# A change to a kernel

A Trainium2 kernel in raw Bass. Each change is traced through the code before it is run; then its result is given, and at the end why.

## The inputs

The reference program's inputs, by name, type and shape:

~~~text
x: float32 [1250, 1024]
src: int32 [40000]
dst: int32 [40000]
L0_gnn_W: float32 [1024, 1024]
L0_gnn_b: float32 [1024]
L0_ffn_Wm: float32 [1024, 1024]
L0_ffn_bm: float32 [1024]
L0_ffn_expert_emb: float32 [128, 16]
L0_ffn_W1: float32 [16, 128, 64]
L0_ffn_b1: float32 [16, 64]
L0_ffn_W2: float32 [16, 64, 128]
L0_ffn_b2: float32 [16, 128]
L0_ffn_Wo: float32 [1024, 1024]
L0_ffn_bo: float32 [1024]
L1_gnn_W: float32 [1024, 1024]
L1_gnn_a: float32 [1, 2048]
L1_ffn_router_w: float32 [1024, 8]
L1_ffn_w1: float32 [1024, 512]
L1_ffn_b1: float32 [512]
L1_ffn_w2: float32 [512, 1024]
L1_ffn_b2: float32 [1024]
L2_gnn_W: float32 [1024, 1024]
L2_gnn_b: float32 [1024]
L2_ffn_W_in: float32 [1024, 512]
L2_ffn_b_in: float32 [512]
L2_ffn_W_out: float32 [512, 1024]
L2_ffn_b_out: float32 [1024]
L3_gnn_rms_w: float32 [1024]
L3_gnn_W_down: float32 [1024, 256]
L3_gnn_Wl: float32 [256, 256]
L3_gnn_Wr: float32 [256, 256]
L3_gnn_att: float32 [4, 64]
L3_gnn_W_up: float32 [256, 1024]
L3_ffn_sg_w: float32 [256, 1024]
L3_ffn_su_w: float32 [256, 1024]
L3_ffn_sd_w: float32 [1024, 256]
L3_ffn_router_w: float32 [8, 1024]
L3_ffn_routing_bias: float32 [8]
L3_ffn_wg: float32 [8, 256, 1024]
L3_ffn_wu: float32 [8, 256, 1024]
L3_ffn_wd: float32 [8, 1024, 256]
~~~

## The kernel

This version passes the check below. Parts that the changes do not touch are left out, as marked.

~~~python
from contextlib import ExitStack
import concourse.bass as bass
from concourse import mybir
F32 = mybir.dt.float32
F16 = mybir.dt.float16
BF16 = mybir.dt.bfloat16
U16 = mybir.dt.uint16
I32 = mybir.dt.int32
ALU = mybir.AluOpType
ACT = mybir.ActivationFunctionType
AX_X = mybir.AxisListType.X
RMAX = bass.bass_isa.ReduceOp.max
P = 128
# ... lines 14 to 16 left out
DIM = 1024
# ... lines 18 to 20 left out
T = -(-NODES // P)
NP = T * P
K = DIM // P
LAST = NODES - (T - 1) * P
EP = 125
# ... lines 26 to 28 left out
HALF = 512
THIRD = [(0, 427), (427, 427), (854, 426)]
PART = [(0, 512), (512, 512), (1024, 256)]
# ... lines 32 to 37 left out
SPAN = EDGES // NC
# ... lines 39 to 44 left out
def wait(e, sem, value):
    if isinstance(value, int) and value <= 0:
        return
    e.wait_ge(sem, value)
def pairs(e, n, body, first=2, last=0):
# ... lines 50 to 57 left out
def singles(e, n, body, first=1, last=0):
# ... lines 59 to 65 left out
def program(nc, A, out):
# ... lines 67 to 73 left out
    with ctx:
# ... lines 75 to 78 left out
        def view(region, start, shape, dt):
            n = 1
            for s in shape:
                n *= s
            words = -(-n * SIZE[dt] // 4)
            ap = region[:, start // 4:start // 4 + words]
            if dt is not F32:
                ap = ap.bitcast(dt)[:, 0:n]
            if len(shape) == 2:
                ap = ap.rearrange("p (a b) -> p a b", a=shape[0])
            return ap
# ... lines 90 to 92 left out
        weights = both[:, 0:K * DIM]
# ... lines 94 to 97 left out
        xhat = sb("xhat", [P, DIM], F32)
        work = sb("work", [P, NP], F32)
        bias = sb("bias", [P, NP], F32)
        cols = sb("cols", [P, 3 * K + 4], F32)
# ... lines 102 to 105 left out
        w_h = view(weights, 0, [K, DIM], F16)
        w_l = view(weights, K * DIM * 2, [K, DIM], BF16)
        coef_h = [view(coef, b * NP * 4, [T, P], F16) for b in range(2)]
        coef_l = [view(coef, b * NP * 4 + NP * 2, [T, P], BF16) for b in range(2)]
        row_h = view(work, 0, [NP], F16)
        row_l = view(work, NP * 2, [NP], BF16)
        z = view(work, 0, [T, P], F32)
        hT_h = view(hidden, 0, [K, NP], F16)
        hT_l = view(hidden, K * NP * 2, [K, NP], BF16)
        fT = (view(hidden, 0, [F // P, NP], F16), view(hidden, F // P * NP * 2, [F // P, NP], BF16))
        half_a = (view(weights, 0, [K, F], F16), view(weights, K * DIM * 2, [K, F], BF16))
        half_b = (view(weights, K * F * 2, [F // P, DIM], F16), view(weights, K * DIM * 2 + K * F * 2, [F // P, DIM], BF16))
# ... lines 118 to 120 left out
        b2 = [(view(coef, at, [P], F16), view(coef, at + 256, [P], BF16)) for at in (8704, 9344)]
        emb_f = view(coef, 9216, [16], F32)
        emb = (view(coef, 9856, [2, 32], F16), view(coef, 9984, [2, 32], BF16))
        pick = [view(xhat, q * 2048, [K, P], F16) for q in range(2)]
        N3 = THIRD[0][1]
        hid = [(view(turned, b * K * N3 * 4, [K, N3], F16), view(turned, b * K * N3 * 4 + K * N3 * 2, [K, N3], BF16))
               for b in range(2)]
        at = 2 * K * N3 * 4
# ... lines 129 to 142 stand in the diff
        r_l = view(coef, 512, [T, 8], F32)
        r_e = view(coef, 832, [T, 8], F32)
        r_o = view(coef, 1152, [T, 8], F32)
# ... lines 146 to 155 left out
        nothing = view(hidden, 23552, [HALF], F16)
        dst16 = view(work, 0, [SPAN], F16)
        spans = view(work, 1024, [8], F32)
        spans_i = view(work, 1056, [8], I32)
        visit_f = view(work, 1088, [3], F32)
        visit_i = view(work, 1104, [3], I32)
        numbers = view(work, 1120, [11], I32)
        ident = sb("ident", [P, P], F32)
        ident16 = sb("ident16", [P, P], F16)
# ... lines 165 to 207 left out
        def late(shape, dt):
# ... lines 209 to 331 left out
        before = area("bias", [P], F16)
# ... lines 333 to 336 left out
        tiles_f = area("bias", [8], F32)
        tiles_i = area("bias", [2, 8], I32)
        tiles_end = area("bias", [8], F32)
        slots_before = area("bias", [8], F32)
        tile_no = area("bias", [TILES], F32)
        tile_expert = area("bias", [TILES], F32)
        meta_f = area("bias", [2], F32)
        meta = area("bias", [2 * TILES + 12], I32)
        tile_set = area("top", [2, TILES], F32)
        passed = area("top", [TILES, 8], F16)
        upto_sum = area("top", [8, 8], F32)
# ... lines 348 to 355 stand in the diff
        s_pad = sem("pad_cleared")
        s_edges = sem("edges_loaded")
        s_const = sem("constants_made")
# ... lines 359 to 392 left out
        s_cols = sem("columns_loaded")
        s_small = sem("small_weights_loaded")
        s_up = sem("up_unit_ready")
        s_up_free = sem("up_unit_free")
        s_up_h = sem("up_high_kept")
        s_emb = sem("small_weights_split")
        s_route0 = sem("logits_turn_step")
        s_logit = sem("logits_ready")
        s_lg = sem("logits_shifted")
        s_ex = sem("logits_exponentiated")
        s_gate = sem("gates_step")
        s_gm = sem("last_gates_kept")
# ... lines 405 to 489 left out
        LOADS = [
            ("L0_gnn_W", A["L0_gnn_W"], w_h, w_l, K, DIM, []),
            ("L0_ffn_Wm", A["L0_ffn_Wm"], w_h, w_l, K, DIM, [(s_out, T)]),
# ... lines 493 to 499 stand in the diff
            ("maxima_in", A["L2_ffn_W_inT"], w_max[:, 0:8], "max", F // P, DIM, [(s_upd, 3 * T)]),
            ("maxima_out", A["L2_ffn_W_out"], w_max[:, 8:16], "max", F // P, DIM, []),
            ("L2_gnn_W_a", A["L2_gnn_WT"][0:HALF, :], w_h[:, 0:K // 2, :], w_l[:, 0:K // 2, :], K // 2, DIM, [(s_up, 3 * K + 3 * F // P)]),
            ("L2_gnn_W_b", A["L2_gnn_WT"][HALF:DIM, :], w_h[:, K // 2:K, :], w_l[:, K // 2:K, :], K // 2, DIM, [(s_out, 6 * T)]),
            ("L2_ffn_W_in", A["L2_ffn_W_in"], half_a[0], "row", K, F, [(s_out, 7 * T), (s_wscale, 3)]),
            ("L2_ffn_W_out", A["L2_ffn_W_out"], half_b[0], "col", F // P, DIM, []),
            ("L3_gnn_W_down", A["L3_gnn_W_down"], down[0], down[1], K, HID, [(s_cols, 80)]),
            ("L3_gnn_Wl", A["L3_gnn_Wl"], wlr[0][:, :, 0:HID], wlr[1][:, :, 0:HID], 2, HID, []),
            ("L3_gnn_Wr", A["L3_gnn_Wr"], wlr[0][:, :, HID:2 * HID], wlr[1][:, :, HID:2 * HID], 2, HID, []),
            ("L3_gnn_W_up", A["L3_gnn_W_up"], w_upp[0], w_upp[1], 2, DIM, [(s_up, 3 * K + 6 * F // P)]),
# ... lines 510 to 512 left out
        for name, _, _, _, blocks, columns, _ in LOADS:
            n += blocks * max(1, columns // HALF)
            PARTS[name] = n
        SPLIT = n - sum(l[4] * max(1, l[5] // HALF) for l in LOADS if isinstance(l[3], str))
        def load_weights(e, store, first, end):
# ... lines 518 to 520 left out
            if store:
                wait(e, s_w, n)
            for name, dram, high, low, blocks, columns, free in LOADS[begin:names.index(end) if end else None]:
# ... lines 524 to 530 left out
                def body(h, name=name, n=n, skipped=skipped, high=high, low=low, src=src, width=width, per=per):
                    for b in range(2):
                        k, c = (h, b * width) if per == 2 else (h * 2 + b, 0)
                        m = n + h * 2 + b
                        part = (slice(None), ds(k, 1), slice(c, c + width))
# ... lines 536 to 541 left out
                        elif store and isinstance(low, str):
# ... lines 543 to 548 left out
                            e.tensor_tensor(high[part], flat, magic[:, 0:1].broadcast_to([P, width]), ALU.subtract).then_inc(s_wq, 1)
                            e.wait_ge(s_wq, q + 3)
                            e.sem_inc(s_w, 1)
                        elif store:
                            if name == "L3_gnn_W_down":
                                e.tensor_tensor(flat, flat, cols[:, k:k + 1].broadcast_to([P, width]), ALU.mult).then_inc(s_rms, 1)
                                e.wait_ge(s_rms, k + 1)
                            e.tensor_copy(high[part], flat).then_inc(s_wh, 1)
                            e.wait_ge(s_wh, h * 2 + (b + 1 + skipped))
                            e.tensor_tensor(low[part], flat, high[part], ALU.subtract).then_inc(s_w, 1)
                        else:
                            wait(e, s_w, m - 1)
                            e.dma_start(flat, src[part]).then_inc(s_stage[b], 16)
# ... lines 562 to 564 left out
        def wait_own(e, what, value):
            wait(e, what, value)
            if not isinstance(value, int):
                e.wait_ge(s_const, 1)
# ... lines 569 to 574 left out
        def load_part(e, store, at, src, row, c, high, low):
# ... lines 576 to 578 left out
            if store:
                e.wait_ge(s_stage[b], (nth + 1) * 16)
                e.tensor_copy(high, parts[b]).then_inc(s_wh, 1)
                e.wait_ge(s_wh, at + 1 - GU0 + SPLIT)
                e.tensor_tensor(low, parts[b], high, ALU.subtract).then_inc(s_w, 1)
            else:
                if later in (2, 3):
                    e.wait_ge(s_gu, U3)
                else:
                    e.wait_ge(s_w, at - (1 if later < 2 else 3))
# ... lines 589 to 598 left out
        def load_expert(e, store, n, first=0, end=12):
# ... lines 600 to 648 left out
        def _(sp):
# ... lines 650 to 714 left out
        def _(pool):
# ... lines 716 to 814 left out
        def _(act):
# ... lines 816 to 827 left out
            def keep_turned_high(i, base):
                wait_own(act, s_turned, base + i + 1)
                act.activation(xT_h[:, :, ds(i * P, P)], ps_turn, ACT.Copy).then_inc(s_turn_h, 1)
            def project_scaled(i, j, idx, scale):
                wait_own(act, s_out, idx * T + i + 1)
                act.activation(h_h[:, ds(i), :], ps_out[j], ACT.Copy, scale=scale[:, ds(i)]).then_inc(s_hh, 1)
            for name, at, n in (("L0_ffn_bm", 0, K), ("L0_ffn_b1", K, K), ("L1_ffn_b1", 2 * K, F // P),
                                ("L2_ffn_b_in", 2 * K + F // P, F // P)):
                act.dma_start(cols[:, at:at + n], A[name]).then_inc(s_cols, 16)
            wait_own(act, s_const, 1)
            act.dma_start(number_table, numbers).then_inc(s_visits_out, 16)
            act.dma_start(slot_table.rearrange("(n p) d -> p n d", p=P), xhat[:, :].unsqueeze(1).broadcast_to([P, TILES, DIM])).then_inc(s_visits_out, 16)
# ... lines 840 to 875 left out
            def row_high(w):
                if not (isinstance(w, int) and w == 0):
                    wait_own(act, s_rowt, 2 * w)
                act.activation(row_h, adj[:, ds(w), :], ACT.Copy).then_inc(s_row_h, 1)
            def coef_high(w, j):
# ... lines 881 to 883 left out
                act.activation(coef_h[j], bank[:, 6:8, :].bitcast(F16)[:, :, 0:5 * P], ACT.Copy).then_inc(s_coef_h, 1)
# ... lines 885 to 904 left out
            wait_own(act, s_out, 2 * T)
            act.dma_start(emb_f, A["L0_ffn_expert_emb"]).then_inc(s_small, 16)
# ... lines 907 to 946 stand in the diff
                    a, n = THIRD[c]
                    def gelu(j):
                        u = s * K + j
                        wait_own(act, s_unit, u + 1)
                        if not (first and jj == 0 and j < 3):
                            wait_own(act, s_hid, u - 2)
                        act.activation(unit[(jj * K + j) % 3][:, 0:n], bank[:, j % 2, 0:n], ACT.Gelu, bias=cols[:, K + j:K + j + 1]).then_inc(s_gelu, 1)
                    def high(j):
                        wait_own(act, s_gated, s * K + (j + 1))
                        if j == 0 and not (first and jj < 2):
                            wait_own(act, s_comb_mm, s - 1)
                        act.activation(hid[b][0][:, j, 0:n], unit[(jj * K + j) % 3][:, 0:n], ACT.Copy).then_inc(s_hid_h, 1)
                    gelu(0)
                    for j in range(1, K):
# ... lines 961 to 966 stand in the diff
                a, n = THIRD[c]
# ... lines 968 to 974 stand in the diff
                keep_before(i, 2 * T)
                std_of(i, 2 * T)
# ... lines 977 to 979 left out
            act.dma_start(cols[:, 0:K], A["L3_gnn_rms_w"]).then_inc(s_cols, 16)
            act.dma_start(bias[:, 0:DIM], A["L1_gnn_a"][:, 0:DIM].partition_broadcast(P)).then_inc(s_bias, 16)
            act.dma_start(work[:, 0:DIM], A["L1_gnn_a"][:, DIM:2 * DIM].partition_broadcast(P)).then_inc(s_bias, 16)
            def project1(i, j):
                wait_own(act, s_out, i + (3 * T + 1))
                act.activation(h_h[:, ds(i), :], ps_out[j], ACT.Copy).then_inc(s_hh, 1)
            pairs(act, T, project1)
            wait_own(act, s_al, 2)
            for c, (a, n) in enumerate(THIRD):
                last = act.activation(bias[:, a:a + n], bank[:, 4 + c, 0:n], ACT.Copy)
# ... lines 990 to 992 left out
            def coef1(i):
                wait_own(act, s_z, i + 1)
                act.activation(work[:, :], work[:, :], ACT.Exp, scale=-1.0, bias=shift[:, 0:1]).then_inc(s_ez, 1)
            def coef1_high(i, j):
# ... lines 997 to 999 left out
                act.activation(coef_h[j], z, ACT.Copy).then_inc(s_coef_h, 1)
# ... lines 1001 to 1003 left out
            def gather1(i, j, more=True):
                wait_own(act, s_neg, i + 1)
                act.activation(xhat[:, :], xhat[:, :], ACT.Exp).then_inc(s_eneg, 1)
                wait_own(act, s_eneg, 2 * i + 1)
                act.activation(xhat[:, :], xhat[:, :], ACT.Copy, bias=-1.0).then_inc(s_eneg, 1)
# ... lines 1009 to 1021 left out
            def up1(f):
                for c, (a, n) in enumerate(THIRD):
                    u = f * 3 + c
                    act.wait_ge(s_up, u + (3 * K + 1))
                    act.activation(spacer[:, 2:3], one16[:, 0:1], ACT.Copy)
                    act.activation(up_buf[c][:, 0:n], bank[:, c, 0:n], ACT.Gelu_apprx_tanh, bias=cols[:, ds(f + 2 * K)]).then_inc(s_up_free, 1)
                    wait_own(act, s_up_free, u + (3 * K + 1))
                    act.activation(fT[0][:, ds(f), a:a + n], up_buf[c][:, 0:n], ACT.Copy).then_inc(s_up_h, 1)
# ... lines 1030 to 1042 left out
            act.activation(w_row, bank[:, 7, 0:F], ACT.Copy).then_inc(s_wscale, 1)
            def project2(i, j):
                wait_own(act, s_sum, i + (3 * T + 1))
                act.activation(h_h[:, ds(i), :], ps_out[j], ACT.Copy, scale=dinv_out[:, ds(i)]).then_inc(s_hh, 1)
            wait_own(act, s_dinv, 2)
            pairs(act, T, project2)
            def coef2_high(i, j):
                if not isinstance(i, int) or i >= 2:
                    wait_own(act, s_out, i + (7 * T - 1))
                act.activation(coef_h[j], adj[:, :, ds(i * P, P)], ACT.Copy).then_inc(s_coef_h, 1)
            coef2_high(0, 0)
            def keep_turned(i, base):
                wait_own(act, s_turned, base + i + 1)
                act.activation(xT_f[:, :, ds(i * P, P)], ps_turn, ACT.Copy).then_inc(s_turn, 1)
# ... lines 1057 to 1181 left out
        def _(dve):
# ... lines 1183 to 1246 left out
            def stats(i, base, updated):
# ... lines 1248 to 1251 left out
                dve.bn_stats(bn[:, 1, :], x[:, ds(i), HALF:DIM].rearrange("p a n -> p (a n)")).then_inc(s_bn, 1)
# ... lines 1253 to 1255 left out
            def normalise(i, base):
# ... lines 1257 to 1259 left out
                wait(dve, s_turned, base + i)
                dve.tensor_scalar(xhat[:, :], x[:, ds(i), :], mv[:, 0:1], rstd[:, :], ALU.subtract, ALU.mult).then_inc(s_xhat, 1)
# ... lines 1262 to 1312 left out
                next_norm(i, 0, keep_turned_low)
            pairs(dve, T - 2, gather0)
            gather0(T - 2, 0)
# ... lines 1316 to 1325 stand in the diff
                dve.memset(emb[0], 0.0)
                link(dve.memset(emb[1], 0.0))
                for q in range(2):
                    last = dve.tensor_copy(emb[0][:, q, q * 16:(q + 1) * 16], emb_f)
# ... lines 1330 to 1337 left out
                for q in range(2):
                    last = dve.tensor_tensor(emb[1][:, q, q * 16:(q + 1) * 16], emb_f, emb[0][:, q, q * 16:(q + 1) * 16], ALU.subtract)
                last.then_inc(s_emb, 1)
                for q in range(2):
                    link(dve.tensor_scalar(b2[q][0], b2_f, part_scale[:, q:q + 1], None, ALU.mult))
                    last = dve.scalar_tensor_tensor(b2[q][1], b2_f, part_scale[:, q:q + 1], b2[q][0], ALU.mult, ALU.subtract)
                last.then_inc(s_emb, 1)
# ... lines 1345 to 1355 left out
                return row[:, 0:like.shape[2]].unsqueeze(1).broadcast_to([P, like.shape[1], like.shape[2]])
            def first_largest(v, top, found, best, scratch):
                link(dve.tensor_tensor(scratch, v, spread(top, v), ALU.is_equal))
# ... lines 1359 to 1378 stand in the diff
                link(dve.tensor_reduce(g_z[p], gates_g[p], AX_X, ALU.add))
                dve.reciprocal(g_z[p], g_z[p])
                link(dve.tensor_tensor(gates_g[p], gates_g[p], t_m[p], ALU.mult))
                dve.tensor_tensor(gates_g[p], gates_g[p], spread(g_z[p], lg[p]), ALU.mult).then_inc(s_gate, 1)
            def gates_low(p):
# ... lines 1384 to 1420 stand in the diff
                            dve.wait_ge(s_spread, u + 1)
                            dve.wait_ge(s_gelu, u + 1)
                            dve.tensor_tensor(unit[(jj * K + j) % 3][:, 0:n], unit[(jj * K + j) % 3][:, 0:n], bank[:, 2 + j % 2, 0:n], ALU.mult).then_inc(s_gated, 1)
                        if j > 0:
                            dve.wait_ge(s_hid_h, u)
                            dve.tensor_tensor(hid[b][1][:, j - 1, 0:n], unit[(jj * K + j - 1) % 3][:, 0:n], hid[b][0][:, j - 1, 0:n],
                                              ALU.subtract).then_inc(s_hid, 1)
# ... lines 1428 to 1434 stand in the diff
            def out0(i, j):
                dve.wait_ge(s_out, i + (2 * T + 1))
                dve.tensor_tensor(ps_out[j], ps_out[j], bias[:, 0:DIM], ALU.add).then_inc(s_sum, 1)
# ... lines 1438 to 1443 left out
            def project1(i, j):
# ... lines 1445 to 1447 left out
                dve.scalar_tensor_tensor(xhat[:, :], ps_out[j], 1.0, bias[:, 0:DIM], ALU.mult, ALU.mult, accum_out=al[:, ds(i)])
                dve.scalar_tensor_tensor(spare, ps_out[j], 1.0, work[:, 0:DIM], ALU.mult, ALU.mult, accum_out=ar[:, ds(i)])
# ... lines 1450 to 1465 left out
            def coef1_scores(i):
                wait(dve, s_coef, i + T)
# ... lines 1468 to 1481 left out
            def gather1(i, j, more=True):
# ... lines 1483 to 1489 left out
                dve.tensor_scalar(xhat[:, :], ps_out[j], rstd[:, :], 0.0, ALU.mult, ALU.min).then_inc(s_neg, 1)
# ... lines 1491 to 1493 left out
                dve.scalar_tensor_tensor(ps_out[j], ps_out[j], rstd[:, :], xhat[:, :], ALU.mult, ALU.max).then_inc(s_step1, 1)
# ... lines 1495 to 1508 left out
            def up1(f):
                for c, (a, n) in enumerate(THIRD):
                    dve.wait_ge(s_up_h, f * 3 + (3 * K + c + 1))
# ... lines 1512 to 1518 left out
            dve.wait_ge(s_logit, 2 * T)
# ... lines 1520 to 1689 left out
            def update_state(i, j, back):
# ... lines 1691 to 1699 left out
                for a in range(2):
                    last = dve.scalar_tensor_tensor(state[:, ds(w + a), :], state[:, ds(w + a), :], decay[v][:, a:a + 1], added[v % 2][:, a:a + 1, :],
# ... lines 1702 to 1847 left out
        def _(pe):
# ... lines 1849 to 1878 left out
            def product(to, lhs, rhs, first, last, blocks, terms=((0, 0), (1, 0), (0, 1))):
                mm = None
                for k in range(first, last):
                    for n, (a, b) in enumerate(terms):
                        mm = pe.matmul(to, lhs(k, a), rhs(k, b), start=(k == 0 and n == 0),
                                       stop=(k == blocks - 1 and n == len(terms) - 1))
                return mm
# ... lines 1886 to 1893 left out
            xT = (xT_h, xT_l)
            hT = (hT_h, hT_l)
            wt = (w_h, w_l)
# ... lines 1897 to 1899 left out
            def project_two(parts):
                for k in range(K):
                    pe.wait_ge(s_w, parts - 2 * (K - 1 - k))
                    for i in range(2):
                        for half in range(2):
                            for n, (a, b) in enumerate(((0, 0), (1, 0), (0, 1))):
                                mm = pe.matmul(bank[:, 2 * i + half, :], xT[a][:, k, i * P:(i + 1) * P], wt[b][:, k, half * HALF:(half + 1) * HALF],
                                               start=(k == 0 and n == 0), stop=(k == K - 1 and n == 2))
                        if k == K - 1:
                            mm.then_inc(s_out, 1)
# ... lines 1910 to 1920 left out
            def turn_row(w, low):
# ... lines 1922 to 1924 left out
                else:
                    pe.wait_ge(s_row_h, w + 1)
                    wait(pe, s_coef, w)
                row, dt, idt = (row_l, BF16, identb) if low else (row_h, F16, ident16)
                for s in range(T):
                    to = bank[:, 6 + s // 5, :].bitcast(dt)[:, (s % 5) * P:(s % 5 + 1) * P]
# ... lines 1931 to 1935 left out
            def gathered_counts(i, j, n_low, between, late, after):
                for half in range(2):
                    to, at = bank[:, 2 * j + half, :], slice(half * HALF, (half + 1) * HALF)
# ... lines 1939 to 1972 left out
            def up_unit(f, c, base, lhs, rhs, blocks, terms=((0, 0), (1, 0), (0, 1))):
                a, n = THIRD[c]
                if isinstance(f, int) and f == 0:
                    if base:
                        pe.wait_ge(s_up_free, base)
                else:
                    pe.wait_ge(s_up_free, f * 3 + (base + c - 2))
                product(bank[:, c, 0:n], lhs, lambda k, b: rhs(k, b, slice(a, a + n)), 0, blocks, blocks, terms).then_inc(s_up, 1)
# ... lines 1981 to 2025 stand in the diff
                    wait(pe, s_comb, s - 1)
                pe.wait_ge(s_hid, s * K + (j + 1))
                product(bank[:, 6 + b, 0:n], lambda k, a: w2[a][:, k, :], lambda k, c: hid[b][c][:, k, 0:n], j, j + 1, K + 1)
                if j == K - 1:
                    a0 = THIRD[third][0]
                    product(bank[:, 6 + b, 0:n], lambda k, a: b2[odd][a][:, :], lambda k, c: gT[:, ds(hp), a0:a0 + n].rearrange("p a n -> p (a n)"),
# ... lines 2032 to 2043 stand in the diff
                            pe.wait_ge(s_gelu, u - 1)
                        product(bank[:, j % 2, 0:n], lambda k, p: w1[p][:, j * P:(j + 1) * P],
                                lambda k, p: hT[p][:, ds(head), a:a + n].rearrange("p a n -> p (a n)"), 0, 1, 1).then_inc(s_unit, 1)
                        if not (first and jj == 0 and j < 2):
                            pe.wait_ge(s_gated, u - 1)
                        pe.matmul(bank[:, 2 + j % 2, 0:n], pick[jj // 3][:, j, :], gT[:, ds(hp), a:a + n].rearrange("p a n -> p (a n)"),
                                  start=True, stop=True).then_inc(s_spread, 1)
# ... lines 2051 to 2057 stand in the diff
            pe.wait_ge(s_w, PARTS["L0_ffn_Wo"])
            pe.wait_ge(s_comb, 3 * K)
            pe.wait_ge(s_gelu, 3 * K * K)
            pe.wait_ge(s_gated, 3 * K * K)
            def out0(i, j):
                if not isinstance(i, int) or i >= 2:
                    pe.wait_ge(s_upd, i + (T - 1))
                tile_row(j, lambda k, a: hT[a][:, k, ds(i * P, P)], lambda k, b: wt[b][:, k, :], K, None,
# ... lines 2066 to 2080 left out
            for c, (a, n) in enumerate(THIRD):
                mm = pe.matmul(bank[:, 4 + c, 0:n], ones[:, :], work[:, a:a + n], start=True, stop=True)
            mm.then_inc(s_al, 1)
# ... lines 2084 to 2107 left out
            def route1(t):
                product(bank[:, 7, ds(t * 8, 8)], lambda k, a: xT[a][:, k, ds(t * P, P)], lambda k, b: router[b][:, k, :],
                        0, K, K).then_inc(s_logit, 1)
            singles(pe, T, route1)
            pe.wait_ge(s_w, PARTS["L1_ffn_w2"])
            pe.wait_ge(s_up_free, 3 * K + 3 * F // P)
# ... lines 2114 to 2122 left out
            pe.matmul(bank[:, 7, 0:F], ones[:, :], work[:, 0:F], start=True, stop=True).then_inc(s_wscale, 1)
# ... lines 2124 to 2144 left out
            pe.wait_ge(s_up_free, 3 * K + 3 * F // P)
            for k in range(K):
                pe.wait_ge(s_q_l, k + 1)
                for c, (a, n) in enumerate(THIRD):
                    for b in range(2):
                        mm = pe.matmul(bank[:, c, 0:n], half_a[0][:, k, 0:P], hT[b][:, k, a:a + n], start=(k == 0 and b == 0),
# ... lines 2151 to 2159 left out
            for k in range(F // P):
                pe.wait_ge(s_hq_l, k + 1)
                for i in range(2):
                    for half in range(2):
                        for a in range(2):
                            mm = pe.matmul(bank[:, 2 * i + half, :], fT[a][:, k, i * P:(i + 1) * P], half_b[0][:, k, half * HALF:(half + 1) * HALF],
# ... lines 2166 to 2194 left out
            def attend(i, j, live):
                if live(0):
                    wait(pe, s_lk, visit(i, j, 1))
                    pe.wait_ge(s_rows, count(i, j, 0, 2, 2))
                    for f in range(2):
                        to = bank[:, j % 2 * 2 + f, 0:SPAN]
# ... lines 2201 to 2203 left out
                    for f in range(2):
                        for q in range(CHUNK):
                            to = bank[:, j % 2 * 2 + f, q * EP:(q + 1) * EP]
# ... lines 2207 to 2234 left out
            for k in range(2):
                for t in range(T):
                    at = k * T + t
# ... lines 2238 to 2259 left out
            def gate_up(unit3):
# ... lines 2261 to 2266 left out
                for to, at in ((4, 0), (6, HID)):
                    mm = product(bank[:, to + unit3 % 2, 0:n], lambda k, p: (gu_h, gu_l)[p][:, 1, k, at + f * P:at + (f + 1) * P],
# ... lines 2269 to 2276 left out
            for t in range(1, T):
                mm = pe.matmul(bank[:, 3, t * 8:T * 8], ones16, chosen[:, 0:(T - t) * 8], start=False, stop=t == T - 1)
# ... lines 2279 to 2291 left out
            def expert(i, j, live):
# ... lines 2293 to 2302 left out
                if live(1):
# ... lines 2304 to 2308 left out
                    for half in range(2):
                        mm = product(bank[:, 4 + 2 * b + half, :], lambda k, p: gatedT[b][p][:, k, :],
                                     lambda k, p: (dn_h, dn_l)[p][:, ds(side3), k, half * HALF:(half + 1) * HALF].rearrange("p a n -> p (a n)"), 0, 2, 2)
                    mm.then_inc(s_y, 1)
                if live(0):
                    pe.wait_ge(s_th, tile(i, j, 0, 2, 1))
                    for f in range(2):
                        mm = pe.transpose(bank[:, 2 + j, f * P:(f + 1) * P], gated[j][:, f * P:(f + 1) * P], ident[:, :])
# ... lines 2317 to 2369 left out
~~~

## The check

Each version is built for the chip and then run in the instruction-level simulator with its race detector on. The run must end, and the outputs must be finite and agree with the reference within bounds. A version can fail by a data race, a semaphore race, a deadlock, NaN or inf, wrong values, a read of memory that it has not written, or a refusal by the build. The simulator fills memory that was never written with NaN and refuses most reads of bytes that still belong to an earlier tile.

## Change 1, to the kernel above

~~~diff
--- before.py
+++ after.py
@@ -129,14 +129,20 @@
         gT = view(turned, at, [K // 2, NP], F16)
         up_buf = [view(work, a * 4, [n], F32) for a, n in THIRD]
         unit = [view(work, b * 1712, [N3], F32) for b in range(2)] + [view(turned, at + K // 2 * NP * 2, [N3], F32)]
-        groups = [n // P * K for _, n in PART]
-        lg = [view(work, 0, [n, 16], F32) for n in groups]
-        gate_parts = [view(work, 0, [n, 32], F16) for n in groups]
-        gates_g = [view(work, n * 64, [n, 16], F32) for n in groups]
-        t_m = [view(xhat, 0, [n, 16], F32) for n in groups[0:2]] + [view(work, 2048, [groups[2], 16], F32)]
-        t_c = [view(xhat, 2048, [n, 16], F32) for n in groups[0:2]] + [view(work, 3072, [groups[2], 16], F32)]
-        logits_now = [view(xhat, 2048, [n], F32) for _, n in PART[0:2]] + [view(work, 3072, [PART[2][1]], F32)]
-        g_m, g_z, g_c = ([view(work, at, [n], F32) for n in groups] for at in (4096, 4224, 4352))
+        G = 2 * T
+        G_AT, G_ROWS = (0, 96, 192, 256), (96, 96, 64, 64)
+        route_sets = [(work, 0, xhat, 0), (weights, 0, weights, 5120)]
+        def routed(make):
+            late = make(*route_sets[1])
+            early = make(*route_sets[0])
+            return [early, early, early, late]
+        lg = routed(lambda r, at, g, g_at: view(r, at, [G, 16], F32))
+        gate_parts = routed(lambda r, at, g, g_at: view(r, at, [G, 32], F16))
+        gates_g = routed(lambda r, at, g, g_at: view(r, at + 1280, [G, 16], F32))
+        t_m = routed(lambda r, at, g, g_at: view(r, at + 2560, [G, 16], F32))
+        t_c = routed(lambda r, at, g, g_at: view(r, at + 3840, [G, 16], F32))
+        logits_now = routed(lambda r, at, g, g_at: view(r, at + 2560, [HALF], F32))
+        g_m, g_z, g_c = (routed(lambda r, at, g, g_at, q=q: view(g, g_at + q * 128, [G], F32)) for q in range(3))
         spare = view(coef, 0, [DIM], F32)
         router_f = view(coef, 0, [K, 8], F32)
         router = (view(coef, 256, [K, 8], F16), view(coef, 384, [K, 8], BF16))
@@ -348,8 +354,8 @@
         gate2 = late([2, T], F32)
         route_bias = late([8], F32)
         bank = ctx.enter_context(nc.psum_tensor("bank", [P, 8, HALF], F32))
-        turned_gates = bank[0:64, 4:8, :].rearrange("p a b -> p (a b)").bitcast(F16).rearrange("p (a b) -> p a b", a=K)
-        turned_last = bank[0:64, 2, :].bitcast(F16).rearrange("p (a b) -> p a b", a=K // 2)
+        raw_logits = [(bank[:, 2, :], bank[:, 3, :])] * 3 + [(bank[:, 4, :], bank[:, 5, :])]
+        turned_gates = [bank[0:64, b:b + 2, :].rearrange("p a b -> p (a b)").bitcast(F16)[:, 0:NP] for b in (4, 6, 2, 4)]
         ps_out = [bank[:, 2 * b:2 * b + 2, :].rearrange("p a b -> p (a b)") for b in range(2)]
         ps_turn = bank[:, 4:6, :].rearrange("p a (b c) -> p (a b) c", c=P)
         s_x = sem("x_loaded")
@@ -493,7 +499,7 @@
             ("L0_ffn_W1", A["L0_ffn_W1"], w1[0].rearrange("p (a n) -> p a n", a=1), w1[1].rearrange("p (a n) -> p a n", a=1),
              1, DIM, [(s_out, 2 * T), (s_cnt, 3 * T)]),
             ("L0_ffn_W2", A["L0_ffn_W2"], w2[0], w2[1], K, P, []),
-            ("L0_ffn_Wo", A["L0_ffn_Wo"], w_h, w_l, K, DIM, [(s_up, 3 * K)]),
+            ("L0_ffn_Wo", A["L0_ffn_Wo"], w_h, w_l, K, DIM, [(s_up, 3 * K), (s_gm, 5)]),
             ("L1_gnn_W", A["L1_gnn_W"], w_h, w_l, K, DIM, [(s_out, 3 * T)]),
             ("L1_ffn_w1", A["L1_ffn_w1"], half_a[0], half_a[1], K, F, [(s_out, 4 * T)]),
             ("L1_ffn_w2", A["L1_ffn_w2"], half_b[0], half_b[1], F // P, DIM, []),
@@ -907,40 +913,42 @@
             for group in range(K):
                 act.dma_start(b2_f[group * 16:(group + 1) * 16, :], A["L0_ffn_b2"]).then_inc(s_small, 16)
             wait_own(act, s_cols, 64)
-            def mixed_high(c, f):
+            def mixed_high(f, c):
                 a, n = PART[c]
-                wait_own(act, s_up, c * K + f + 1)
-                act.activation(hT_h[:, f, a:a + n], bank[:, f % 2, 0:n], ACT.Identity, bias=cols[:, f:f + 1]).then_inc(s_up_h, 1)
+                u = f * 3 + c
+                wait_own(act, s_up, u + 1)
+                act.activation(hT_h[:, f, a:a + n], bank[:, u % 2, 0:n], ACT.Identity, bias=cols[:, f:f + 1]).then_inc(s_up_h, 1)
             def keep_logits(p):
                 wait_own(act, s_route0, 2 * p + 1)
-                if p == 2:
-                    wait_own(act, s_gate, 11)
-                act.activation(logits_now[p], bank[:, 2, 0:PART[p][1]], ACT.Copy).then_inc(s_route0, 1)
+                wait_own(act, s_gate, 6 * p - 3)
+                act.activation(logits_now[p][0:64, :], raw_logits[p][0][0:64, :], ACT.Copy)
+                act.activation(logits_now[p][64:96, 0:2 * P], raw_logits[p][0][64:96, 0:2 * P], ACT.Copy).then_inc(s_route0, 1)
             def exponentiate(p):
                 wait_own(act, s_gate, 6 * p + 1)
                 act.activation(gates_g[p], lg[p], ACT.Exp).then_inc(s_gate, 1)
             def gates_high(p):
                 wait_own(act, s_gate, 6 * p + 3)
                 act.activation(gate_parts[p][:, :, 0:16], gates_g[p], ACT.Copy).then_inc(s_gate, 1)
-            for c in range(3):
-                for f in range(K):
-                    mixed_high(c, f)
-                    if c and f == 1:
-                        keep_logits(c - 1)
-                    if c and f == 3:
-                        exponentiate(c - 1)
-                    if c and f == 6:
-                        gates_high(c - 1)
-            keep_logits(2)
+            def keep_gates(p):
+                wait_own(act, s_gate, 6 * p + 6)
+                act.activation(gT[0:64, p, :], turned_gates[p], ACT.Copy).then_inc(s_gm, 1)
+            for f in range(K):
+                p = f // 2 - 1
+                for c in range(3):
+                    mixed_high(f, c)
+                    if p >= 0:
+                        if f % 2 == 0 and c == 0:
+                            keep_logits(p)
+                        if f % 2 == 0 and c == 2:
+                            exponentiate(p)
+                        if f % 2 == 1 and c == 1:
+                            gates_high(p)
             wait_own(act, s_up, 3 * K)
-            wait_own(act, s_gate, 12)
-            for p in range(2):
-                a, n = PART[p]
-                act.activation(gT[0:64, :, a:a + n], turned_gates[:, p * (K // 2):(p + 1) * (K // 2), :], ACT.Copy).then_inc(s_gm, 1)
-                if p == 0:
-                    exponentiate(2)
-            gates_high(2)
-            def experts(hp, first=False):
+            keep_gates(0)
+            keep_gates(2)
+            keep_gates(1)
+            keep_logits(3)
+            def experts(hp, first=False, routes=False):
                 for jj in range(6):
                     s, b, c = hp * 6 + jj, jj % 2, jj % 3
                     head = hp * 2 + jj // 3
@@ -961,6 +969,12 @@
                         gelu(j)
                         high(j - 1)
                     high(K - 1)
+                    if first and jj == 1:
+                        exponentiate(3)
+                    if routes and jj == 0:
+                        gates_high(3)
+                    if routes and jj == 2:
+                        keep_gates(3)
                     if not (first and jj == 0):
                         comb_high(s - 1, 1 - b, (jj - 1) % 3, hp * 2 + (jj - 1) // 3)
             def comb_high(s, b, c, head):
@@ -968,7 +982,8 @@
                 wait_own(act, s_comb_mm, s + 1)
                 act.activation(hT_h[:, ds(head), a:a + n], bank[:, 6 + b, 0:n], ACT.Copy).then_inc(s_comb_h, 1)
             experts(0, True)
-            with act.Fori(1, K // 2) as hp:
+            experts(1, False, True)
+            with act.Fori(2, K // 2) as hp:
                 experts(hp)
             comb_high(3 * K - 1, 1, 2, K - 1)
             def out0(i, j):
@@ -1316,10 +1331,11 @@
             gather0(T - 1, 1, False)
             keep_turned_low(T - 1, T)
             dve.wait_ge(s_cols, 64)
-            def mixed_low(c, f):
+            def mixed_low(f, c):
                 a, n = PART[c]
-                dve.wait_ge(s_up_h, c * K + f + 1)
-                dve.scalar_tensor_tensor(hT_l[:, f, a:a + n], bank[:, f % 2, 0:n], cols[:, f:f + 1], hT_h[:, f, a:a + n],
+                u = f * 3 + c
+                dve.wait_ge(s_up_h, u + 1)
+                dve.scalar_tensor_tensor(hT_l[:, f, a:a + n], bank[:, u % 2, 0:n], cols[:, f:f + 1], hT_h[:, f, a:a + n],
                                          ALU.add, ALU.subtract).then_inc(s_up_free, 1)
             def split_small():
                 dve.wait_ge(s_small, 16 * (K + 1))
@@ -1359,20 +1375,22 @@
                 link(dve.tensor_tensor(scratch, scratch, along(rank, v), ALU.mult))
                 link(dve.tensor_reduce(best, scratch, AX_X, ALU.max))
                 link(dve.tensor_tensor(found, scratch, spread(best, v), ALU.is_equal))
-            def choose_first(p):
-                raw = bank[:, 3, 0:PART[p][1]].rearrange("p (g e) -> p g e", e=16)
-                dve.wait_ge(s_logit, (4, 8, 10)[p])
+            def shift_logits(p):
+                raw = raw_logits[p][1][:, 0:G * 16].rearrange("p (g e) -> p g e", e=16)
+                dve.wait_ge(s_logit, (3, 6, 8, 10)[p])
                 link(dve.tensor_reduce(g_m[p], raw, AX_X, ALU.max))
                 if p:
                     dve.wait_ge(s_gate, 6 * p)
                 dve.tensor_tensor(lg[p], raw, spread(g_m[p], lg[p]), ALU.subtract).then_inc(s_gate, 1)
                 dve.wait_ge(s_gate, 6 * p + 1)
+            def choose_first(p):
                 link(dve.memset(g_m[p], 0.0))
                 first_largest(lg[p], g_m[p], t_m[p], g_c[p], t_c[p])
-            def choose_second(p):
+            def drop_first(p):
                 dve.wait_ge(s_gate, 6 * p + 2)
                 link(dve.scalar_tensor_tensor(lg[p], t_m[p], -BIG, lg[p], ALU.mult, ALU.add))
                 link(dve.tensor_reduce(g_m[p], lg[p], AX_X, ALU.max))
+            def choose_second(p):
                 first_largest(lg[p], g_m[p], t_c[p], g_c[p], t_c[p])
                 link(dve.tensor_tensor(t_m[p], t_m[p], t_c[p], ALU.add))
             def weigh_gates(p):
@@ -1384,37 +1402,46 @@
                 dve.wait_ge(s_gate, 6 * p + 4)
                 link(dve.tensor_tensor(gates_g[p], gates_g[p], gate_parts[p][:, :, 0:16], ALU.subtract))
                 dve.tensor_scalar(gate_parts[p][:, :, 16:32], gates_g[p], GATE_LOW, None, ALU.mult).then_inc(s_gate, 1)
-            dve.wait_ge(s_cols, 64)
-            for c in range(3):
-                for f in range(K):
-                    mixed_low(c, f)
-                    if c == 0 and f == 2:
+            for f in range(K):
+                p = f // 2 - 1
+                for c in range(3):
+                    mixed_low(f, c)
+                    if f == 0 and c == 2:
                         split_small()
-                    if c and f == 2:
-                        choose_first(c - 1)
-                    if c and f == 4:
-                        choose_second(c - 1)
-                    if c and f == 5:
-                        weigh_gates(c - 1)
-                    if c and f == 6:
-                        gates_low(c - 1)
+                    if p >= 0:
+                        if f % 2 == 0 and c == 1:
+                            shift_logits(p)
+                            choose_first(p)
+                        if f % 2 == 0 and c == 2:
+                            drop_first(p)
+                            choose_second(p)
+                        if f % 2 == 1 and c == 0:
+                            weigh_gates(p)
+                        if f % 2 == 1 and c == 1:
+                            gates_low(p)
             make_pick()
             dve.wait_ge(s_up, 3 * K)
-            dve.memset(gT[64:P], 0.0)
-            choose_first(2)
-            choose_second(2)
-            weigh_gates(2)
-            gates_low(2)
-            dve.wait_ge(s_gate, 18)
-            dve.tensor_copy(gT[0:64, :, PART[2][0]:NP], turned_last).then_inc(s_gm, 1)
+            dve.memset(gT[64:P], 0.0).then_inc(s_gm, 1)
             def comb_low(s, b, c, head):
                 a, n = THIRD[c]
                 dve.wait_ge(s_comb_h, s + 1)
                 dve.tensor_tensor(hT_l[:, ds(head), a:a + n], bank[:, 6 + b, 0:n], hT_h[:, ds(head), a:a + n], ALU.subtract).then_inc(s_comb, 1)
-            def experts(hp, first=False):
+            def experts(hp, first=False, routes=False):
                 for jj in range(6):
                     s, b, c = hp * 6 + jj, jj % 2, jj % 3
                     a, n = THIRD[c]
+                    if first and jj == 1:
+                        shift_logits(3)
+                    if first and jj == 3:
+                        choose_first(3)
+                    if first and jj == 4:
+                        drop_first(3)
+                    if first and jj == 5:
+                        choose_second(3)
+                    if routes and jj == 0:
+                        weigh_gates(3)
+                    if routes and jj == 1:
+                        gates_low(3)
                     for j in range(K + 1):
                         u = s * K + j
                         if j < K:
@@ -1428,7 +1455,8 @@
                     if not (first and jj == 0):
                         comb_low(s - 1, 1 - b, (jj - 1) % 3, hp * 2 + (jj - 1) // 3)
             experts(0, True)
-            with dve.Fori(1, K // 2) as hp:
+            experts(1, False, True)
+            with dve.Fori(2, K // 2) as hp:
                 experts(hp)
             comb_low(3 * K - 1, 1, 2, K - 1)
             dve.wait_ge(s_bias, 32)
@@ -1981,45 +2009,45 @@
             pe.wait_ge(s_turn, 2 * T)
             pe.wait_ge(s_upd, T)
             pe.wait_ge(s_w, PARTS["L0_ffn_Wm"])
-            def mix(c, f):
+            def mix(f, c):
                 a, n = PART[c]
-                wait(pe, s_up_free, c * K + f - 1)
-                product(bank[:, f % 2, 0:n], lambda k, p: wt[p][:, k, f * P:(f + 1) * P], lambda k, p: xT[p][:, k, a:a + n], 0, K, K).then_inc(s_up, 1)
+                u = f * 3 + c
+                wait(pe, s_up_free, u - 1)
+                product(bank[:, u % 2, 0:n], lambda k, p: wt[p][:, k, f * P:(f + 1) * P], lambda k, p: xT[p][:, k, a:a + n], 0, K, K).then_inc(s_up, 1)
             def route(p):
-                a, n = PART[p]
-                pe.wait_ge(s_up_free, (p + 1) * K)
+                pe.wait_ge(s_up_free, 6 * (p + 1))
                 pe.wait_ge(s_emb, 1)
-                for pair in range(K // 2):
+                for part, (a, n) in enumerate(PART):
                     for q in range(2):
                         for m, (b, c) in enumerate(((0, 0), (1, 0), (0, 1))):
-                            mm = pe.matmul(bank[pair * 32:(pair + 1) * 32, 2, 0:n], emb[b][:, q, :], hT[c][:, pair * 2 + q, a:a + n],
+                            mm = pe.matmul(raw_logits[p][0][part * 32:(part + 1) * 32, 0:n], emb[b][:, q, :], hT[c][:, p * 2 + q, a:a + n],
                                            start=(q == 0 and m == 0), stop=(q == 1 and m == 2))
                 mm.then_inc(s_route0, 1)
             def turn_logits(p):
-                n = PART[p][1] // P
                 pe.wait_ge(s_route0, 2 * p + 2)
-                for t in range(n):
-                    mm = pe.transpose(bank[:, 3, t * P:(t + 1) * P], logits_now[p][:, t * P:(t + 1) * P], ident[:, :])
-                mm.then_inc(s_logit, n)
+                for j in range(4):
+                    mm = pe.transpose(raw_logits[p][1][:, G_AT[j]:G_AT[j] + G_ROWS[j]], logits_now[p][0:G_ROWS[j], j * P:(j + 1) * P],
+                                      ident[0:G_ROWS[j], 0:G_ROWS[j]])
+                mm.then_inc(s_logit, (3, 3, 2, 2)[p])
             def turn_gates(p):
                 pe.wait_ge(s_gate, 6 * p + 5)
-                for hp in range(K // 2):
-                    to = turned_gates[:, p * (K // 2) + hp, :] if p < 2 else turned_last[:, hp, :]
-                    for t in range(PART[p][1] // P):
-                        mm = pe.transpose(to[:, t * P:(t + 1) * P], gate_parts[p][:, t * K + hp * 2:t * K + hp * 2 + 2, :].rearrange("p a b -> p (a b)"), ident16[:, :])
+                for t in range(T):
+                    at = G_AT[t % 4] // 16 + t // 4 * 2
+                    mm = pe.transpose(turned_gates[p][:, t * P:(t + 1) * P], gate_parts[p][:, at:at + 2, :].rearrange("p a b -> p (a b)"), ident16[:, :])
                 mm.then_inc(s_gate, 1)
-            for c in range(3):
-                for f in range(K):
-                    mix(c, f)
-                    if c and f == 0:
-                        route(c - 1)
-                    if c and f == 2:
-                        turn_logits(c - 1)
-                if c:
-                    turn_gates(c - 1)
-            route(2)
-            turn_logits(2)
-            turn_gates(2)
+            for f in range(K):
+                p = f // 2 - 1
+                for c in range(3):
+                    mix(f, c)
+                    if p >= 0:
+                        if f % 2 == 0 and c == 0:
+                            route(p)
+                        if f % 2 == 0 and c == 1:
+                            turn_logits(p)
+                        if f % 2 == 1 and c == 2:
+                            turn_gates(p)
+            pe.wait_ge(s_gm, 2)
+            route(3)
             def expert_out(s, b, j, third, hp, odd):
                 n = THIRD[third][1]
                 if j == 0:
@@ -2032,12 +2060,16 @@
                             K, K + 1, K + 1, ((0, 0), (1, 0))).then_inc(s_comb_mm, 1)
             pe.wait_ge(s_w, PARTS["L0_ffn_W2"])
             pe.wait_ge(s_emb, 2)
-            pe.wait_ge(s_gm, 3)
-            def experts(hp, first=False):
+            pe.wait_ge(s_gm, 4)
+            def experts(hp, first=False, routes=False):
                 for jj in range(6):
                     s, b, c = hp * 6 + jj, jj % 2, jj % 3
                     head = hp * 2 + jj // 3
                     a, n = THIRD[c]
+                    if first and jj == 1:
+                        turn_logits(3)
+                    if routes and jj == 2:
+                        turn_gates(3)
                     for j in range(K):
                         u = s * K + j
                         if not (first and jj == 0 and j < 2):
@@ -2051,7 +2083,9 @@
                         if not (first and jj == 0):
                             expert_out(s - 1, 1 - b, j, (jj - 1) % 3, hp if jj else hp - 1, (jj - 1) % 6 // 3)
             experts(0, True)
-            with pe.Fori(1, K // 2) as hp:
+            experts(1, False, True)
+            pe.wait_ge(s_gm, 5)
+            with pe.Fori(2, K // 2) as hp:
                 experts(hp)
             for j in range(K):
                 expert_out(3 * K - 1, 1, j, 2, K // 2 - 1, 1)
~~~

### Trace

1. The diff, hunk by hunk.
- Views: routing scratch becomes G = 20 groups per head pair. Pairs 0..2 use `work` and `xhat`, pair 3 uses `weights` 0..5455.
- PSUM: `raw_logits` use banks 2/3, or 4/5 for pair 3. `turned_gates` start at banks 4, 6, 2, 4.
- LOADS: `L0_ffn_Wo` also waits (s_gm, 5).
- ACT: `mixed_high(f, c)`, `keep_logits`, new `keep_gates`, pair 3 spread into `experts(0)` and `experts(1)`, Fori from 2.
- DVE: same order change, `shift_logits` and `drop_first` split out, memset now increments s_gm, `turned_last` copy gone, one repeated s_cols wait gone.
- PE: route, transposes and mix by pair; new waits s_gm 2, 4, 5.

2. Shapes. With T=10, `G_AT` (0,96,192,256) and `G_ROWS` (96,96,64,64) cover 320 = 20*16 columns. Node tile t = part*4 + j lies at group `G_AT[j]//16 + part*2`. For t=0 that is 0, for t=5 (j=1, part 1) 8, for t=9 (j=1, part 2) 10. `turn_gates` uses exactly this. Rows 64:96 exist only for columns 0..255, and `keep_logits` copies that part only; transposes j=2,3 read 64 rows. No unwritten element is read. Output starts are partitions 0, 32, 64, legal column tiles. The fp16 gates need 1280 slots; tile 8 begins at 1024, on the bank boundary.

3. SBUF bytes. lg and gate_parts take 0..1279, gates_g 1280..2559, t_m 2560..3839, t_c 3840..5119, logits_now 2560..4607. `work` is 5120 bytes. Could logits_now for p overwrite t_m of p-1? `wait_own(act, s_gate, 6 * p - 3)` gives 3 for p=1, the value reached only by `weigh_gates(0)`'s last instruction, after t_m's last read. Could `lg[p]` overwrite gate_parts still being transposed? `dve.wait_ge(s_gate, 6 * p)` closes it.

4. s_gate per pair: shift 1, exp 2, weigh 3, high 4, low 5, turn 6. Each step waits on its predecessor, so three engines share it in one chain. s_logit thresholds 3, 6, 8, 10 match increments 3, 3, 2, 2. s_route0 alternates PE and ACT, each waiting for the other.

5. First loop progress. At u=6 PE issues mix, then `route(0)` waiting s_up_free 6, supplied by DVE lows 0..5; s_emb 1 comes from `split_small` after low 2. ACT keeps logits after high 6. PE turns after mix 7, and DVE shifts after low 7. At u=10 DVE `gates_low(0)` waits 4 from ACT after high 10; PE `turn_gates(0)` follows mix 11. `shift_logits(1)` at u=13 needs 6, already issued. Last: `turn_gates(2)` after mix 23 makes 18. There is no cycle.

6. Banks in that loop. `route(1)` overwrites bank 2 after PE waited s_route0 2. Bank 3 is rewritten by `turn_logits(1)` after s_route0 4, which implies s_gate 3 and therefore shift(0). Pair 2's gates reuse banks 2/3 after s_gate 17, past every raw read. Mix uses only 0 and 1.

7. Pair 3 and weights. Does it overwrite Wm while mix reads it? ACT passed `wait_own(act, s_up, 3 * K)` before `keep_logits(3)`; DVE waited too. Wo is gated by (s_gm, 5), and the fifth increment comes from `keep_gates(3)`, after s_gate 24. The lines that execute that free list are left out. By its free list, which asks nothing of mix, W1 is loaded apart from Wm's bytes.

8. Progress in experts. At jj=1 PE `turn_logits(3)` needs s_route0 8, issued by ACT before experts. DVE shift gives 19, ACT exp at the end of jj=1 gives 20, DVE `drop_first` at jj=4 takes it. In experts(1) weigh 21, high 22 after ACT jj=0, low 23 at DVE jj=1, turn 24 at PE jj=2, keep at ACT jj=2. `pe.wait_ge(s_gm, 5)` comes before the Fori that reads gT of pair 3. Banks 4/5 are unused by unit (0,1), spread (2,3) and output (6,7). That closes deadlock here.

9. gT: ACT writes rows 0:64 and DVE rows 64:128, disjoint, both after s_up 24, so xT is no longer read. `make_pick` precedes the memset on DVE, and PE's s_gm 4 needs all four first increments. Fifth cannot arrive before that wait passes, since it depends on PE's `turn_gates(3)`. So 4 and 5 are full totals.

10. What does `pe.wait_ge(s_gm, 2)` mean? It must protect banks 4/5, read by `keep_gates(0)`, before `route(3)` writes bank 4. Increments that can have happened: DVE memset (after s_up 24 and `make_pick`), ACT `keep_gates(0)`, `keep_gates(2)`, `keep_gates(1)`. ACT's are in queue order, but is the memset ordered against them? `keep_gates(0)` needs s_up 24 and s_gate 6; `keep_gates(2)` needs s_gate 18, raised by PE after DVE's `gates_low(2)`, which comes before the memset in DVE order. Nothing in ACT waits for the memset, and nothing printed before the memset waits for an ACT keep.

11. Hence value 2 is reached as memset + keep(0) or as keep(0) + keep(2), depending on speed. For the data both sets include keep(0), as ScalarE's queue is strict FIFO (the Trainium skill's PSUM page), so the PSUM bytes themselves seem safe. But the wait is still one that different increments can meet: on one schedule it certifies the memset, on another `keep_gates(2)`. The old code only waited for s_gm 3, the full total, where arrival order did not matter. This is the one partial threshold on a semaphore that two unordered engines raise.

12. Remaining places. The removed s_cols wait repeated an identical earlier one. `mixed_low` keeps the s_up_h pairing with u. The late g_m, g_z, g_c at 5120, 5248, 5376 stay clear of t_c. Later absolute waits on s_gate in the omitted lines cannot be judged.

13. Forecast: dataflow, layouts and bank reuse hold up. The expected first failure is the semaphore check at `pe.wait_ge(s_gm, 2)`, since its second increment is not determined; the pairing exists on every schedule. The doubt is that both pairings happen to protect the right data.

Verdict before the run: it fails with a semaphore race (chance of passing: 30 in 100).

### Result

The version failed with a semaphore race.

~~~text
SemaphoreRace: DVE (I-9424) increments semaphore 152:last_gates_kept from 3 to 4 and is not ordered after PE (I-17281)'s wait for it >= 2, which can be met by Activation (I-5834) (incremented it to 1), Activation (I-5836) (incremented it to 2) and also by Activation (I-5834) (incremented it to 1) and this update: on hardware the wait may pass after either.
~~~

## Trying a fix

Steps 10 and 11 found it: PE's `pe.wait_ge(s_gm, 2)` counts Activation's 5834 and 5836, or 5834 and DVE's unordered memset 9424. A repair must make the counted set unique; 4 takes all four early increments, including `keep_gates(0)`.

~~~diff
--- before.py
+++ after.py
@@ -2047,5 +2047,5 @@
                         if f % 2 == 1 and c == 2:
                             turn_gates(p)
-            pe.wait_ge(s_gm, 2)
+            pe.wait_ge(s_gm, 4)
             route(3)
             def expert_out(s, b, j, third, hp, odd):
~~~

Four is the full total of the memset and the keeps of pairs 0, 2 and 1; the fifth increment needs `turn_gates(3)`, which PE issues later, so no other set can meet the wait. None of the four needs `route(3)`, and `keep_logits(3)` follows the keeps, so no deadlock is seen. `experts(0)` already required 4. The remaining risk is a second fault hidden behind this one, likely in the reuse of `weights` or in left-out lines. Chance of passing: 84 in 100.

The patched version passed the check.

The run confirms that 4, the total before `keep_gates(3)`, leaves no second set, and that the wait causes no deadlock in the simulator; the patched version was not run on a chip. It cures the fault with more order than the data needs: `route(3)` needs only `keep_gates(0)` from this semaphore. Given up is its overlap with the memset, `keep_gates(2)` and `keep_gates(1)`. The later `pe.wait_ge(s_gm, 4)` becomes redundant.

## Why change 1 failed

Where every increment is 1, as on this semaphore, an increment that a wait did not count is safe only when it is ordered after the wait or after the increments counted; the memset is neither, and the race detector applies that rule. Before the change the printed PE wait on this semaphore took its full total of 3, two increments from ACT and one from DVE's `turned_last` copy, so arrival order could not matter.

On a chip the printed code shows no harm from this pair. ScalarE is strict FIFO by the Trainium skill's PSUM page, so any two of the increments include `keep_gates(0)`, the reader of the banks that `route(3)` and `turn_logits(3)` overwrite. A run on a chip was not made.

The trace in hindsight. The trace reached the real cause; steps 9, 10 and 11 decided it and hold. Step 7 rested on left-out lines: the placement of `w1` is not printed, so "W1 is loaded apart from Wm's bytes" is an inference. The patched version passes with the same layouts and, but for the later start of `route(3)`, the same printed order, which in the simulator bears out steps 2 to 8 on banks, deadlock and the reuse of `weights`.

To carry over. When more than one engine or DMA raises a semaphore and a wait takes less than the total, list every set of increments that can meet that wait. If more than one set can, the check refuses it even when each set protects the data.
